# A change to a kernel

A Trainium2 kernel in Tile for eight cores. Each change is traced through the code before it is run; then its result is given, and at the end why.

## The inputs

From the reference program:

~~~python
kernel_name = 'mk_decoder_postln_d1_seqx_r8_79df36'
~~~

The reference program's inputs, by name, type and shape, before any split over the cores:

~~~text
x: bfloat16 [1, 1024, 128]
ctx_1024: bfloat16 [1, 6404, 128]
L0_attn_Wu: bfloat16 [128, 128]
L0_attn_bu: bfloat16 [128]
L0_attn_Wv: bfloat16 [128, 128]
L0_attn_bv: bfloat16 [128]
L0_attn_W1: bfloat16 [64, 64]
L0_attn_b1: bfloat16 [64]
L0_attn_W2: bfloat16 [64, 64]
L0_attn_b2: bfloat16 [64]
L0_attn_W3: bfloat16 [64, 128]
L0_attn_b3: bfloat16 [128]
L0_attn_Wo: bfloat16 [128, 128]
L0_attn_bo: bfloat16 [128]
L0_xattn_ln_l_w: bfloat16 [128]
L0_xattn_ln_l_b: bfloat16 [128]
L0_xattn_ln_c_w: bfloat16 [128]
L0_xattn_ln_c_b: bfloat16 [128]
L0_xattn_Wq: bfloat16 [128, 1024]
L0_xattn_Wkv: bfloat16 [128, 2048]
L0_xattn_Wo: bfloat16 [1024, 128]
L0_xattn_bo: bfloat16 [128]
L0_ffn_Wr: bfloat16 [8, 128]
L0_ffn_We: bfloat16 [8, 128, 128]
~~~

## The kernel

This version passes the check below. Parts that the changes do not touch are left out, as marked.

~~~python
import math
import ml_dtypes
import numpy as np
import concourse.bass as bass
import concourse.tile as tile
from concourse import mybir
from concourse.kernels.custom_comms.mesh import tile_mesh_einops_device
BF = mybir.dt.bfloat16
F32 = mybir.dt.float32
ACT = mybir.ActivationFunctionType
ALU = mybir.AluOpType
AX = mybir.AxisListType
ENG = mybir.EngineType
C8 = ("core_a", "core_b", "hbm")
GROUPS = [list(range(8))]
EPS = 1e-5
CAP = 385
E11 = float(np.exp(11.0))
EM11 = float(np.exp(-11.0))
RA, RB = 104, 96
def input_shard_spec():
    return {
        "L0_attn_Wu": (None, C8),
        "L0_attn_bu": (C8,),
        "L0_attn_Wv": (None, C8),
        "L0_attn_bv": (C8,),
        "L0_attn_W3": (None, C8),
        "L0_attn_b3": (C8,),
# ... lines 29 to 31 left out
def _tables():
    bf = ml_dtypes.bfloat16
    L, E = 1024, 64
    pos = np.arange(L, dtype=np.float64)[:, None]
    div = np.exp(np.arange(0, E, 2, dtype=np.float64) * -(math.log(10000.0) / E))
    pe = np.zeros((L, E))
    pe[:, 0::2] = np.sin(pos * div)
    pe[:, 1::2] = np.cos(pos * div)
    peT = pe.T.astype(np.float32)
    hi = peT.astype(bf)
    lo = (peT - hi.astype(np.float32)).astype(bf)
    pe_hl = np.concatenate([hi, lo], 0)
    th = np.pi * (2 * np.arange(128) + 1) / 256.0
    r = np.arange(128)
    t = np.arange(256)
    fwd = np.concatenate([np.cos(np.outer(r, th)), -np.sin(np.outer(r, th))], 1)
    inv = np.concatenate([np.cos(np.outer(th, t)), -np.sin(np.outer(th, t))], 1) / 128.0
    eye = np.eye(128)
    cen = eye - 1.0 / 128
    up = np.triu(np.ones((128, 128)), 1)
    sel = np.tile(np.eye(16), (8, 1))
    sel2 = np.zeros((128, 12))
    sel2[:24] = np.tile(np.eye(12), (2, 1))
    dec = np.exp(-0.01 * (np.arange(8)[None, :] * 128 + np.arange(128)[:, None])).astype(np.float32)
    ca = np.concatenate([eye, fwd], 1).astype(np.float32).astype(bf)
    cb = np.concatenate([inv, cen, up, sel, sel2], 1).astype(np.float32).astype(bf)
    return pe_hl, ca, cb, dec
def kernel(tc, ins, outs):
    nc = tc.nc
    out = outs[0]
    pe_np, ca_np, cb_np, dec_np = _tables()
    pe_d = nc.inline_tensor(pe_np, name="tab_pe")
    ca_d = nc.inline_tensor(ca_np, name="tab_ca")
    cb_d = nc.inline_tensor(cb_np, name="tab_cb")
    dec_d = nc.inline_tensor(dec_np, name="tab_dec")
    pid = nc.partition_id()
# ... lines 68 to 74 stand in the diff
        tc.psum_pool(name="psM", bufs=2) as psM,
        tc.manual_schedule(engines={ENG.PE, ENG.Activation, ENG.DVE}),
    ):
        def bank():
            return psM.tile([128, 512], F32, name="m", tag="m")
        def bankb():
            return psM.tile([128, 1024], BF, name="mb", tag="m")
        def sbank():
            return psS.tile([128, 2, 512], F32, name="S", tag="S")
        mm = nc.tensor.matmul
        V, A = nc.vector, nc.scalar
        pe = cp.tile([128, 1024], BF, name="pe")
        ca = cp.tile([128, 384], BF, name="ca")
        cb = cp.tile([128, 796], BF, name="cb")
        x_nat = cp.tile([128, 8, 128], BF, name="x_nat")
        cxa = cp.tile([RA, 4, 128], BF, name="cxa")
        cxb = cp.tile([RB, 4, 128], BF, name="cxb")
        cxt = cp.tile([4, 128], BF, name="cxt")
# ... lines 93 to 100 stand in the diff
        wkv = cp.tile([128, 2, 128], BF, name="wkv")
        wo2 = cp.tile([128, 128], BF, name="wo2")
        wr_n = cp.tile([8, 128], BF, name="wr_n")
        we = cp.tile([128, 8, 128], BF, name="we")
# ... lines 105 to 129 stand in the diff
        nc.sync.dma_start(wq[:], ins["L0_xattn_Wq"][:, :])
        nc.sync.dma_start(cxt[:], ctx[6400:6404, :])
        nc.sync.dma_start(wo2[:], ins["L0_xattn_Wo"][:, :])
        nc.gpsimd.dma_start(wr_n[:], ins["L0_ffn_Wr"][:, :])
        nc.gpsimd.dma_start(we[:], ins["L0_ffn_We"][:, :, :].rearrange("e d f -> d e f"))
        ident = ca[:, 0:128]
        fwd = ca[:, 128:384]
        inv = cb[:, 0:512]
        cen = cb[:, 512:640]
# ... lines 139 to 145 stand in the diff
        avg = cp.tile([128, 128], BF, name="avg")
        V.memset(avg[:], 1.0 / 128)
# ... lines 148 to 243 stand in the diff
            for w, src in ((0, vri), (1, vsw)):
                n = 8 - k
                t = wp.tile([128, 2, 8, 16], BF, name=f"t{w}{k}")
# ... lines 247 to 254 stand in the diff
            mm(pc, inv[:, ri * 256 : ri * 256 + 128], ys[:, ri], start=(ri == 0), stop=False, skip_group_check=True)
        for ri in range(2):
# ... lines 257 to 262 stand in the diff
            nc.tensor.transpose(pt[0:16, tb * 128 : tb * 128 + 128], yb[:, tb, :], ident)
        V.tensor_copy(ysend[:, 0:512], pt[0:16, 0:512])
        A.copy(ysend[:, 512:1024], pt[0:16, 512:1024])
        yT = cp.tile([128, 1024], BF, name="yT")
        tile_mesh_einops_device(tc, yT[:], ysend[:], repeat="R c n -> S (R c) n", replica_groups=GROUPS, stream="y")
# ... lines 268 to 274 stand in the diff
        colsb = cp.tile([128, 6], BF, name="colsb")
# ... lines 276 to 287 stand in the diff
        mm(pcol[:, 9:10], cen, colsb[:, 0:1], start=True, stop=True, skip_group_check=True)
        mm(pcol[:, 10:11], cen, colsb[:, 5:6], start=True, stop=True, skip_group_check=True)
        bcol = cp.tile([128, 8], F32, name="bcol")
# ... lines 291 to 300 stand in the diff
        def kv_mm(ci, pk, pvv):
            src, c, base = chunks[ci]
            flat = src[:].rearrange("p r s -> p (r s)")
            n = min(512, flat.shape[1] - c)
            mm(pk[:, 0:n], wkvf[:, 0, :], flat[:, c : c + n], start=True, stop=True)
            for i in range(n // 128):
                mm(pvv[:, i * 128 : i * 128 + 128], flat[:, c + i * 128 : c + i * 128 + 128], wkvf[:, 1, :], start=True, stop=True, skip_group_check=True)
            return base + c, n
        def kev(eng, o, n, pk):
            if eng is A:
                A.activation(kT[:, o : o + n], pk[:, 0:n], ACT.Identity, bias=b_k)
            else:
# ... lines 313 to 324 stand in the diff
            mm(dst, cen, xT[:, sl], start=True, stop=False)
            mm(dst, wo1[:], yT[:, sl], start=False, stop=False)
# ... lines 327 to 333 stand in the diff
        mm(pvar, avg[:], sq[:], start=True, stop=True)
        l2 = ep.tile([128, 256], F32, name="l2")
        A.activation(l2[:], pvar, ACT.Ln, bias=epsb[:, 1:2], scale=1.0 + EPS)
# ... lines 337 to 423 stand in the diff
                ps = bank()
                for w in range(2):
# ... lines 426 to 494 stand in the diff
                ts = slice(i * 128, i * 128 + 128)
                mm(lgp[:, 8 * i : 8 * i + 8], zh[:, ts], wrT[:], start=(i == 0), stop=False, skip_group_check=True)
                mm(lgp[:, 8 * i : 8 * i + 8], zl[:, ts], wrT[:], start=False, stop=True, skip_group_check=True)
# ... lines 498 to 557 stand in the diff
            nc.sync.dma_start(out[0, qs, :].rearrange("(a p) f -> p a f", p=128), ob[:])
        def qk(i):
            p, b = divmod(i, 25)
            S = psS.tile([128, 2, 2, NQ], F32, name="S", tag="S")
            for j in range(2):
                s0 = (b * 2 + j) * 128
                for c in range(2):
                    for h in range(2):
                        hs = slice(64 * h, 64 * h + 64)
                        mm(S[64 * c : 64 * c + 64, h, j, :], kT[hs, s0 + 64 * c : s0 + 64 * c + 64], qT[hs, p * NQ : p * NQ + NQ], start=True, stop=True, skip_group_check=True)
            return S
        ods = {0: None}
        def av(i):
            p, b = divmod(i, 25)
            if b == 0:
                ods[p] = psO.tile([128, 2, 2, NQ], F32, name="od")
            od, P = ods[p], Ps.pop(i)
            for j in range(2):
                s = b * 2 + j
                for oi in range(2):
                    for rh in range(2):
                        rs_ = slice(64 * rh, 64 * rh + 64)
                        for h in range(2):
                            w = vS[rs_, s, 64 * h : 64 * h + 64] if oi == 0 else ones[rs_, 0:64]
                            mm(od[64 * h : 64 * h + 64, rh, oi, :], w, P[rs_, h, j, :], start=(s == 0 and oi == 0), stop=(s == 49 and rh == 1), skip_group_check=True)
            if b == 24:
                ts = slice(32 * p, 32 * p + 4)
                for oi in range(2):
                    for h in range(2):
                        w = vT[ts, 64 * h : 64 * h + 64] if oi == 0 else ones[ts, 0:64]
                        mm(od[64 * h : 64 * h + 64, 0, oi, :], w, Pt[ts, h, :], start=False, stop=True, skip_group_check=True)
        def evac(p):
            od = ods[p]
            o1 = ep.tile([128, 2, NQ], F32, name="o1")
            V.tensor_copy(o1[:], od[:, 1])
# ... lines 593 to 604 stand in the diff
            V.tensor_scalar(P[:], P[:], E11, EM11, op0=ALU.min, op1=ALU.max)
# ... lines 606 to 636 stand in the diff
~~~

## The check

Each version is built for the chip and then run in the instruction-level simulator with its race detector on. The run must end, and the outputs must be finite and agree with the reference within bounds. A version can fail by a data race, a semaphore race, a deadlock, NaN or inf, wrong values, a read of memory that it has not written, or a refusal by the build. The simulator fills memory that was never written with NaN and refuses most reads of bytes that still belong to an earlier tile. Tile gives a tile its slot at its first write; tiles of one tag take their slots in the order in which the code first writes them, while other ready work may be reordered; a deadlock over slots is found when the kernel is built.

## Change 1, to the kernel above

~~~diff
--- before.py
+++ after.py
@@ -68,7 +68,7 @@
     with (
         tc.sbuf_pool(name="const", bufs=1) as cp,
         tc.sbuf_pool(name="work", bufs=1) as wp,
-        tc.sbuf_pool(name="ptile", bufs=5) as pp,
+        tc.sbuf_pool(name="ptile", bufs=7) as pp,
         tc.sbuf_pool(name="ep", bufs=2) as ep,
         tc.psum_pool(name="psS", bufs=2) as psS,
         tc.psum_pool(name="psO", bufs=1) as psO,
@@ -93,8 +93,9 @@
         w1 = cp.tile([128, 64], BF, name="w1")
         w2 = cp.tile([128, 64], BF, name="w2")
         w3 = cp.tile([128, 16], BF, name="w3")
+        b12 = cp.tile([128, 2], BF, name="b12")
         wuv = cp.tile([128, 32], BF, name="wuv")
-        row = cp.tile([1, 176 + 768], BF, name="row")
+        row = cp.tile([1, 48 + 768], BF, name="row")
         dec = cp.tile([128, 8], F32, name="dec")
         wo1 = cp.tile([128, 128], BF, name="wo1")
         wq = cp.tile([128, 128], BF, name="wq")
@@ -105,25 +106,27 @@
         ctx = ins["ctx_1024"][0]
         def rowload(eng, a, n, name):
             eng.dma_start(row[0:1, a : a + n], ins[name][:].unsqueeze(0))
-        nc.scalar.dma_start(pe[:], pe_d[:, :])
-        nc.sync.dma_start(ca[:], ca_d[:, :])
+        def dup(eng, dst, name, n):
+            eng.dma_start(dst, ins[name][:, :].unsqueeze(0).to_broadcast([2, 64, n]))
+        nc.sync.dma_start(cxa[:], ctx[bass.ds(pid * 800, 4 * RA), :].rearrange("(p j) d -> p j d", j=4))
+        dup(nc.scalar, w1[:], "L0_attn_W1", 64)
+        nc.sync.dma_start(pe[:], pe_d[:, :])
+        nc.scalar.dma_start(ca[:], ca_d[:, :])
         nc.sync.dma_start(x_nat[:], ins["x"][0].rearrange("(p a) d -> p a d", a=8))
-        nc.scalar.dma_start(w1[:], ins["L0_attn_W1"][:, :].unsqueeze(0).to_broadcast([2, 64, 64]))
-        rowload(nc.scalar, 0, 64, "L0_attn_b1")
-        nc.sync.dma_start(cxa[:], ctx[bass.ds(pid * 800, 4 * RA), :].rearrange("(p j) d -> p j d", j=4))
-        nc.scalar.dma_start(w2[:], ins["L0_attn_W2"][:, :].unsqueeze(0).to_broadcast([2, 64, 64]))
-        rowload(nc.gpsimd, 64, 64, "L0_attn_b2")
-        nc.scalar.dma_start(w3[:], ins["L0_attn_W3"][:, :].unsqueeze(0).to_broadcast([2, 64, 16]))
-        rowload(nc.gpsimd, 128, 16, "L0_attn_bu")
-        rowload(nc.gpsimd, 144, 16, "L0_attn_bv")
-        rowload(nc.gpsimd, 160, 16, "L0_attn_b3")
+        nc.scalar.dma_start(b12[:, 0:1], ins["L0_attn_b1"][:].unsqueeze(1).unsqueeze(0).to_broadcast([2, 64, 1]))
+        dup(nc.scalar, w2[:], "L0_attn_W2", 64)
+        nc.gpsimd.dma_start(b12[:, 1:2], ins["L0_attn_b2"][:].unsqueeze(1).unsqueeze(0).to_broadcast([2, 64, 1]))
+        rowload(nc.gpsimd, 0, 16, "L0_attn_bu")
+        rowload(nc.gpsimd, 16, 16, "L0_attn_bv")
+        rowload(nc.gpsimd, 32, 16, "L0_attn_b3")
         nc.sync.dma_start(wuv[:, 0:16], ins["L0_attn_Wu"][:, :])
         nc.sync.dma_start(wuv[:, 16:32], ins["L0_attn_Wv"][:, :])
+        dup(nc.sync, w3[:], "L0_attn_W3", 16)
         nc.gpsimd.dma_start(dec[:], dec_d[:, :])
+        nc.sync.dma_start(cxb[:], ctx[bass.ds(pid * 800 + 4 * RA, 4 * RB), :].rearrange("(p j) d -> p j d", j=4))
         nc.sync.dma_start(cb[:], cb_d[:, :])
-        nc.sync.dma_start(cxb[:], ctx[bass.ds(pid * 800 + 4 * RA, 4 * RB), :].rearrange("(p j) d -> p j d", j=4))
         for i, n in enumerate(["L0_attn_bo", "L0_xattn_ln_l_w", "L0_xattn_ln_l_b", "L0_xattn_ln_c_w", "L0_xattn_ln_c_b", "L0_xattn_bo"]):
-            rowload(nc.gpsimd, 176 + 128 * i, 128, n)
+            rowload(nc.gpsimd, 48 + 128 * i, 128, n)
         wkv_v = ins["L0_xattn_Wkv"][:, :].rearrange("d (g n) -> d g n", g=2)
         nc.sync.dma_start(wkv[:], wkv_v[:, :, bass.ds(pid * 128, 128)])
         nc.sync.dma_start(wo1[:], ins["L0_attn_Wo"][:, :])
@@ -139,7 +142,8 @@
         upm = cb[:, 640:768]
         sel = cb[:, 768:784]
         sel2 = cb[0:24, 784:796]
-        ones = cp.tile([128, 512], BF, name="ones")
+        A.preload_act_table_set("gelu_apprx_tanh_and_others")
+        ones = cp.tile([128, 128], BF, name="ones")
         V.memset(ones[:], 1.0)
         w3z = cp.tile([128, 2, 16], BF, name="w3z")
         V.memset(w3z[:], 0.0)
@@ -148,96 +152,101 @@
         epsb = cp.tile([128, 2], F32, name="epsb")
         V.memset(epsb[:, 0:1], EPS)
         V.memset(epsb[:, 1:2], EPS * EPS)
-        mhalf = cp.tile([128, 4], F32, name="mhalf")
+        mhalf = cp.tile([128, 16], F32, name="mhalf")
         V.memset(mhalf[:], -0.5)
+        econ = cp.tile([128, 2], F32, name="econ")
+        V.memset(econ[:], float(np.e))
         kTz = cp.tile([128, 4, 2, 128], BF, name="kTz")
-        V.memset(kTz[:], 0.0)
-        A.preload_act_table_set("gelu_apprx_tanh_and_others")
+        nc.gpsimd.memset(kTz[:], 0.0)
+        def cstat1(cx, mv, j, R):
+            st = ep.tile([R, 6], F32, name="bst")
+            V.bn_stats(st[:], cx[:, j, :])
+            V.bn_aggr(mv[:, j, :], st[:])
+        def prsqrt(o, i, R, n):
+            nc.gpsimd.tensor_scalar(o, i, EPS, None, op0=ALU.add)
+            nc.gpsimd.tensor_tensor(o, o, mhalf[0:R, 0:n], op=ALU.pow)
+        def crstd(mv, R, nm):
+            rs = wp.tile([R, 4], F32, name=f"crs{nm}")
+            prsqrt(rs[:], mv[:, :, 1], R, 4)
+            nm_ = wp.tile([R, 4], F32, name=f"cnm{nm}")
+            nc.gpsimd.tensor_tensor(nm_[:], mv[:, :, 0], rs[:], op=ALU.mult)
+            nc.gpsimd.tensor_scalar(nm_[:], nm_[:], -1.0, None, op0=ALU.mult)
+            return rs, nm_
+        def cnorm(cx, R, st, nm):
+            rs, nm_ = st
+            cn = wp.tile([R, 4, 128], BF, name=f"cn{nm}")
+            for j in range(4):
+                A.activation(cn[:, j, :], cx[:, j, :], ACT.Identity, bias=nm_[:, j : j + 1], scale=rs[:, j : j + 1])
+            return cn
+        cAa = cp.tile([128, 8, 4 * RA], BF, name="cAa")
+        cAb = cp.tile([128, 8, 4 * RB], BF, name="cAb")
+        cTa = cp.tile([128, 4 * RA], BF, name="cTa")
+        cTb = cp.tile([128, 4 * RB], BF, name="cTb")
+        def ctransp(cn, R, cT):
+            ps = bankb()
+            for j in range(4):
+                nc.tensor.transpose(ps[:, j * R : j * R + R], cn[:, j, :], ca[0:R, 0:R])
+            A.copy(cT[:], ps[:, 0 : 4 * R])
+        mva = wp.tile([RA, 4, 2], F32, name="mva")
+        mvb = wp.tile([RB, 4, 2], F32, name="mvb")
+        for j in range(4):
+            cstat1(cxa, mva, j, RA)
+        sta = crstd(mva, RA, "a")
+        b12f = cp.tile([128, 2], F32, name="b12f")
+        V.tensor_copy(b12f[:, 0:1], b12[:, 0:1])
         sc1 = sbank()
         for hf in range(2):
             hs = slice(64 * hf, 64 * hf + 64)
-            mm(sc1[hs, 0, :], w1[:], pe[:, hf * 512 : hf * 512 + 512], start=True, stop=False, skip_group_check=True)
+            mm(sc1[hs, 0, :], w1[:], pe[:, hf * 512 : hf * 512 + 512], start=True, stop=True, skip_group_check=True)
+        h1 = wp.tile([128, 512], BF, name="h1")
+        A.activation(h1[:], sc1[:, 0, :], ACT.Gelu_apprx_tanh, bias=b12f[:, 0:1])
+        xT = cp.tile([128, 1024], BF, name="xT")
+        xTv = xT[:].rearrange("d (p a) -> d a p", a=8)
+        px = [bankb(), bankb()]
+        pxv = [t[:, 0:512].rearrange("d (a p) -> d a p", a=4) for t in px]
+        for i in range(4):
+            nc.tensor.transpose(pxv[0][:, i, :], x_nat[:, i, :], ident)
+        V.tensor_copy(xTv[:, 0:4, :], pxv[0])
+        V.tensor_copy(b12f[:, 1:2], b12[:, 1:2])
         for hf in range(2):
             hs = slice(64 * hf, 64 * hf + 64)
-            mm(sc1[hs, 0, :], row[0:1, 0:64], ones[0:1, :], start=False, stop=True, skip_group_check=True)
-        h1 = wp.tile([128, 512], BF, name="h1")
-        A.activation(h1[:], sc1[:, 0, :], ACT.Gelu_apprx_tanh)
-        xT = cp.tile([128, 1024], BF, name="xT")
-        xTv = xT[:].rearrange("d (p a) -> d a p", a=8)
-        px = bankb()
-        for i in range(8):
-            nc.tensor.transpose(px[:, i * 128 : i * 128 + 128], x_nat[:, i, :], ident)
-        pxv = px[:].rearrange("d (a p) -> d a p", a=8)
-        V.tensor_copy(xTv[:, 0:4, :], pxv[:, 0:4, :])
-        A.copy(xTv[:, 4:8, :], pxv[:, 4:8, :])
-        def cstats(cx, R, nm):
-            mv = wp.tile([R, 4, 2], F32, name=f"mv{nm}")
-            for j in range(4):
-                st = ep.tile([R, 6], F32, name="bst")
-                V.bn_stats(st[:], cx[:, j, :])
-                V.bn_aggr(mv[:, j, :], st[:])
-            rs = wp.tile([R, 4], F32, name=f"crs{nm}")
-            nc.gpsimd.tensor_scalar(rs[:], mv[:, :, 1], EPS, None, op0=ALU.add)
-            nc.gpsimd.tensor_tensor(rs[:], rs[:], mhalf[0:R, :], op=ALU.pow)
-            return mv, rs
-        def cnorm(cx, R, mv, rs, nm):
-            cn = wp.tile([R, 4, 128], BF, name=f"cn{nm}")
-            for j in range(4):
-                V.tensor_scalar(cn[:, j, :], cx[:, j, :], mv[:, j, 0:1], rs[:, j : j + 1], op0=ALU.subtract, op1=ALU.mult)
-            return cn
-        mva, rsa = cstats(cxa, RA, "a")
-        for hf in range(2):
-            hs = slice(64 * hf, 64 * hf + 64)
-            mm(sc1[hs, 1, :], w2[hs, :], h1[hs, :], start=True, stop=False, skip_group_check=True)
-        for hf in range(2):
-            hs = slice(64 * hf, 64 * hf + 64)
-            mm(sc1[hs, 1, :], row[0:1, 64:128], ones[0:1, :], start=False, stop=True, skip_group_check=True)
+            mm(sc1[hs, 1, :], w2[hs, :], h1[hs, :], start=True, stop=True, skip_group_check=True)
         h2 = wp.tile([128, 512], BF, name="h2")
-        A.activation(h2[:], sc1[:, 1, :], ACT.Gelu_apprx_tanh)
-        A.preload_act_table_set("natural_log_exp_and_others")
+        for i in range(4, 8):
+            nc.tensor.transpose(pxv[1][:, i - 4, :], x_nat[:, i, :], ident)
+        V.tensor_copy(xTv[:, 4:8, :], pxv[1])
+        A.activation(h2[:], sc1[:, 1, :], ACT.Gelu_apprx_tanh, bias=b12f[:, 1:2])
         for hf in range(2):
             V.tensor_copy(w3z[64 * hf : 64 * hf + 64, hf, :], w3[64 * hf : 64 * hf + 64, :])
         sc2 = sbank()
         pu = sc2[:, 0, 0:256].rearrange("p (a c) -> p a c", a=8)
-        mm(pu, ones[0:1, 0:128], row[0:1, 128:160].unsqueeze(1).to_broadcast([1, 8, 32]), start=True, stop=False, skip_group_check=True)
+        ph = sc2[:, 0, 256:384].rearrange("p (a c) -> p a c", a=8)
+        mm(pu, ones[0:1, :], row[0:1, 0:32].unsqueeze(1).to_broadcast([1, 8, 32]), start=True, stop=False, skip_group_check=True)
+        mm(ph, ones[0:1, :], row[0:1, 32:48].unsqueeze(1).to_broadcast([1, 8, 16]), start=False, stop=False, skip_group_check=True)
         for tb in range(8):
             mm(pu[:, tb, :], xT[:, tb * 128 : tb * 128 + 128], wuv[:], start=False, stop=True, skip_group_check=True)
+        for tb in range(8):
+            mm(ph[:, tb, :], h2[:, (tb % 4) * 128 : (tb % 4) * 128 + 128], w3z[:, tb // 4, :], start=False, stop=True, skip_group_check=True)
         vb = wp.tile([128, 8, 16], BF, name="vb")
         V.tensor_copy(vb[:], pu[:, :, 16:32])
+        hd = wp.tile([128, 8, 16], BF, name="hd")
+        V.tensor_tensor(hd[:], ph, dec[:].unsqueeze(2).to_broadcast([128, 8, 16]), op=ALU.mult)
         ub = wp.tile([128, 8, 16], F32, name="ub")
+        A.copy(ub[:], pu[:, :, 0:16])
         def spectrum(bk, src):
             pv = bk.rearrange("p (b a c) -> p b a c", b=2, a=8)
             for ri in range(2):
                 mm(pv[:, ri], fwd[:, ri * 128 : ri * 128 + 128], src, start=True, stop=True, skip_group_check=True)
             return pv
         pv = spectrum(sc2[:, 1, 0:256], vb[:])
-        ph = sc2[:, 0, 256:384].rearrange("p (a c) -> p a c", a=8)
-        mm(ph, ones[0:1, 0:128], row[0:1, 160:176].unsqueeze(1).to_broadcast([1, 8, 16]), start=False, stop=False, skip_group_check=True)
-        for tb in range(8):
-            mm(ph[:, tb, :], h2[:, (tb % 4) * 128 : (tb % 4) * 128 + 128], w3z[:, tb // 4, :], start=False, stop=True, skip_group_check=True)
         vri = wp.tile([128, 2, 8, 16], BF, name="vri")
         vsw = wp.tile([128, 2, 8, 16], BF, name="vsw")
         V.tensor_copy(vri[:], pv)
+        pv = spectrum(sc2[:, 1, 256:512], hd[:])
+        hri = wp.tile([128, 2, 8, 16], BF, name="hri")
+        A.copy(hri[:], pv)
         V.tensor_scalar(vsw[:, 0], vri[:, 1], -1.0, None, op0=ALU.mult)
         V.tensor_copy(vsw[:, 1], vri[:, 0])
-        cna = cnorm(cxa, RA, mva, rsa, "a")
-        hd = wp.tile([128, 8, 16], BF, name="hd")
-        V.tensor_tensor(hd[:], ph, dec[:].unsqueeze(2).to_broadcast([128, 8, 16]), op=ALU.mult)
-        cAa = cp.tile([128, 8, 4 * RA], BF, name="cAa")
-        cAb = cp.tile([128, 8, 4 * RB], BF, name="cAb")
-        cTa = cp.tile([128, 4 * RA], BF, name="cTa")
-        cTb = cp.tile([128, 4 * RB], BF, name="cTb")
-        def ctransp(cn, R, cT, eng):
-            ps = bankb()
-            for j in range(4):
-                nc.tensor.transpose(ps[:, j * R : j * R + R], cn[:, j, :], ca[0:R, 0:R])
-            eng(cT[:], ps[:, 0 : 4 * R])
-        ctransp(cna, RA, cTa, A.copy)
-        tile_mesh_einops_device(tc, cAa[:], cTa[:], repeat="R p s -> S p R s", replica_groups=GROUPS, stream="c")
-        pv = spectrum(sc2[:, 1, 256:512], hd[:])
-        hri = wp.tile([128, 2, 8, 16], BF, name="hri")
-        V.tensor_copy(hri[:], pv)
-        A.copy(ub[:], pu[:, :, 0:16])
         py = bank()
         pyv = py[:, 0:256].rearrange("p (b a c) -> p b a c", b=2, a=8)
         for k in range(8):
@@ -247,8 +256,14 @@
                 hb = hri[:, w, k, :].unsqueeze(1).unsqueeze(1).to_broadcast([128, 2, n, 16])
                 V.tensor_tensor(t[:, :, 0:n, :], src[:, :, 0:n, :], hb, op=ALU.mult)
                 mm(pyv[:, :, k:8, :], ident, t[:, :, 0:n, :], start=(k == 0 and w == 0), stop=(k == 7 and w == 1), skip_group_check=True)
+        cna = cnorm(cxa, RA, sta, "a")
+        ctransp(cna, RA, cTa)
+        tile_mesh_einops_device(tc, cAa[:], cTa[:], repeat="R p s -> S p R s", replica_groups=GROUPS, stream="c")
+        A.preload_act_table_set("natural_log_exp_and_others")
         ys = wp.tile([128, 2, 8, 16], BF, name="ys")
         V.tensor_copy(ys[:], pyv)
+        cstat1(cxb, mvb, 0, RB)
+        cstat1(cxb, mvb, 1, RB)
         ps = bank()
         pc = ps[:, 0:128].rearrange("p (a c) -> p a c", a=8)
         for ri in range(2):
@@ -257,6 +272,9 @@
             mm(pc[:, 1:8, :], inv[:, ri * 256 + 128 : ri * 256 + 256], ys[:, ri, 0:7, :], start=False, stop=(ri == 1), skip_group_check=True)
         yb = wp.tile([128, 8, 16], BF, name="yb")
         V.tensor_tensor(yb[:], pc, ub[:], op=ALU.mult)
+        cstat1(cxb, mvb, 2, RB)
+        cstat1(cxb, mvb, 3, RB)
+        stb = crstd(mvb, RB, "b")
         ysend = wp.tile([16, 1024], BF, name="ysend")
         pt = bankb()
         for tb in range(8):
@@ -268,7 +286,7 @@
         sc3 = sbank()
         pcol = sc3[:, 0, 0:16]
         for i in range(6):
-            mm(pcol[:, i : i + 1], row[0:1, 176 + 128 * i : 304 + 128 * i], ones[0:1, 0:1], start=True, stop=True, skip_group_check=True)
+            mm(pcol[:, i : i + 1], row[0:1, 48 + 128 * i : 176 + 128 * i], ones[0:1, 0:1], start=True, stop=True, skip_group_check=True)
         cols = cp.tile([128, 6], F32, name="cols")
         V.tensor_copy(cols[:], pcol[:, 0:6])
         c_lw, c_cw = cols[:, 1:2], cols[:, 3:4]
@@ -276,12 +294,6 @@
         V.tensor_copy(colsb[:], pcol[:, 0:6])
         wkvf = cp.tile([128, 2, 128], BF, name="wkvf")
         V.tensor_scalar(wkvf[:], wkv[:], c_cw, None, op0=ALU.mult)
-        wqf = cp.tile([128, 128], BF, name="wqf")
-        V.tensor_scalar(wqf[:], wq[:], c_lw, 0.125, op0=ALU.mult, op1=ALU.mult)
-        wm = wp.tile([128, 1], F32, name="wm")
-        V.tensor_reduce(wm[:], wo1[:], axis=AX.X, op=ALU.add)
-        wmn = wp.tile([128, 128], BF, name="wmn")
-        V.tensor_scalar(wmn[:], avg[:], wm[:], -1.0, op0=ALU.mult, op1=ALU.mult)
         mm(pcol[:, 6:7], wq[:], colsb[:, 2:3], start=True, stop=True, skip_group_check=True)
         mm(pcol[:, 7:8], wkv[:, 0, :], colsb[:, 4:5], start=True, stop=True, skip_group_check=True)
         mm(pcol[:, 8:9], wkv[:, 1, :], colsb[:, 4:5], start=True, stop=True, skip_group_check=True)
@@ -291,10 +303,12 @@
         V.tensor_copy(bcol[:, 0:5], pcol[:, 6:11])
         V.tensor_scalar(bcol[:, 0:1], bcol[:, 0:1], 0.125, None, op0=ALU.mult)
         b_q, b_k, b_v, b_o1, b_o2, b_po = [bcol[:, i : i + 1] for i in range(6)]
-        mvb, rsb = cstats(cxb, RB, "b")
-        cnb = cnorm(cxb, RB, mvb, rsb, "b")
-        ctransp(cnb, RB, cTb, V.tensor_copy)
-        tile_mesh_einops_device(tc, cAb[:], cTb[:], repeat="R p s -> S p R s", replica_groups=GROUPS, stream="c")
+        wqf = cp.tile([128, 128], BF, name="wqf")
+        V.tensor_scalar(wqf[:], wq[:], c_lw, 0.125, op0=ALU.mult, op1=ALU.mult)
+        wm = wp.tile([128, 1], F32, name="wm")
+        V.tensor_reduce(wm[:], wo1[:], axis=AX.X, op=ALU.add)
+        wmn = wp.tile([128, 128], BF, name="wmn")
+        V.tensor_scalar(wmn[:], avg[:], wm[:], -1.0, op0=ALU.mult, op1=ALU.mult)
         kT = cp.tile([128, 6400], BF, name="kT")
         vS = cp.tile([128, 50, 128], BF, name="vS")
         chunks = [(cAa, c, 0) for c in range(0, 3328, 512)] + [(cAb, c, 3328) for c in range(0, 3072, 512)]
@@ -313,12 +327,22 @@
                 V.tensor_scalar(kT[:, o : o + n], pk[:, 0:n], b_k, None, op0=ALU.add)
         def vev(eng, o, n, pvv):
             (A.copy if eng is A else V.tensor_copy)(vS[:, o // 128 : (o + n) // 128, :], pvv[:, 0:n].rearrange("p (a c) -> p a c", c=128))
-        NPRE = 5
         od0 = psO.tile([128, 2, 512], F32, name="od")
-        for ci in range(NPRE):
-            o, n = kv_mm(ci, od0[:, 0, :], od0[:, 1, :])
-            kev(A, o, n, od0[:, 0, :])
-            vev(A, o, n, od0[:, 1, :])
+        kvb = [(od0[:, 0, :], od0[:, 1, :])]
+        kvn = [0]
+        def kv_pre(banks):
+            ci = kvn[0]
+            kvn[0] += 1
+            pk, pvv = banks if banks else (bank(), bank())
+            o, n = kv_mm(ci, pk, pvv)
+            kev(A, o, n, pk)
+            vev(V, o, n, pvv)
+        cnb = cnorm(cxb, RB, stb, "b")
+        kv_pre(kvb[0])
+        ctransp(cnb, RB, cTb)
+        tile_mesh_einops_device(tc, cAb[:], cTb[:], repeat="R p s -> S p R s", replica_groups=GROUPS, stream="c")
+        kv_pre(None)
+        kv_pre(kvb[0])
         x1 = cp.tile([128, 1024], F32, name="x1")
         qT = cp.tile([128, 1024], BF, name="qT")
         def zmm(dst, sl):
@@ -327,7 +351,7 @@
             mm(dst, wmn[:], yT[:, sl], start=False, stop=True)
         s0 = slice(0, 256)
         zt = sbank()
-        pz, pvar, pq = zt[:, 0, 0:256], zt[:, 1, 0:256], zt[:, 0, 256:512]
+        pz, pvar = zt[:, 0, 0:256], zt[:, 1, 0:256]
         zmm(pz, s0)
         sq = ep.tile([128, 256], BF, name="sq1")
         A.activation(sq[:], pz, ACT.Square, bias=b_o1)
@@ -337,87 +361,84 @@
         A.activation(l2[:], l2[:], ACT.Exp, scale=-0.5)
         lat = ep.tile([128, 256], BF, name="lat")
         V.scalar_tensor_tensor(lat[:], pz, b_o1, l2[:], op0=ALU.add, op1=ALU.mult)
+        pq0 = bank()
+        mm(pq0[:, 0:256], wqf[:], lat[:], start=True, stop=True)
         l1 = ep.tile([128, 256], F32, name="l1")
         A.activation(l1[:], pvar, ACT.Ln, bias=epsb[:, 0:1])
         A.activation(l1[:], l1[:], ACT.Exp, scale=-0.5)
-        pq0 = bank()
-        mm(pq0[:, 0:256], wqf[:], lat[:], start=True, stop=True)
         V.tensor_scalar(qT[:, s0], pq0[:, 0:256], b_q, None, op0=ALU.add)
         V.scalar_tensor_tensor(x1[:, s0], pz, b_o1, l1[:], op0=ALU.add, op1=ALU.mult)
+        kv_pre(kvb[0])
         wrT = cp.tile([128, 8], BF, name="wrT")
         vT = cp.tile([128, 128], BF, name="vT")
         Pt = cp.tile([128, 2, 256], BF, name="Pt")
-        ident32 = cp.tile([128, 128], F32, name="ident32")
         def bg_first():
-            for ci in range(NPRE, len(chunks)):
+            for ci in range(kvn[0], len(chunks)):
                 pk, pvv = bank(), bank()
                 o, n = kv_mm(ci, pk, pvv)
                 kev(V, o, n, pk)
-                yield
+                yield 1
                 vev(V, o, n, pvv)
-                yield
-            ps = bankb()
-            nc.tensor.transpose(ps[:, 0:8], wr_n[:], ca[0:8, 0:8])
-            V.tensor_copy(wrT[:], ps[:, 0:8])
+                yield 1
             st = ep.tile([4, 6], F32, name="bstt")
             mvt = wp.tile([4, 2], F32, name="mvt")
             V.bn_stats(st[:], cxt[:])
             V.bn_aggr(mvt[:], st[:])
             lt = wp.tile([4, 1], F32, name="lt")
-            A.activation(lt[:], mvt[:, 1:2], ACT.Ln, bias=epsb[0:4, 0:1])
-            A.activation(lt[:], lt[:], ACT.Exp, scale=-0.5)
+            prsqrt(lt[:], mvt[:, 1:2], 4, 1)
+            zs = wp.tile([128, 768], F32, name="zs")
+            sqr = wp.tile([128, 768], BF, name="sqr")
+            for c in range(3):
+                cs = slice(256 * c, 256 * c + 256)
+                ps = bank()
+                zmm(ps[:, 0:256], slice(256 + 256 * c, 512 + 256 * c))
+                yield 1
+                V.tensor_scalar(zs[:, cs], ps[:, 0:256], b_o1, None, op0=ALU.add)
+                V.tensor_tensor(sqr[:, cs], zs[:, cs], zs[:, cs], op=ALU.mult)
             cnt = wp.tile([4, 128], BF, name="cnt")
             V.tensor_scalar(cnt[:], cxt[:], mvt[:, 0:1], lt[:], op0=ALU.subtract, op1=ALU.mult)
-            yield
-            ps = bankb()
-            nc.tensor.transpose(ps[:, 0:4], cnt[:], ca[0:4, 0:4])
+            yield 1
+            ps = bank()
+            for b in range(6):
+                mm(ps[:, b : b + 1], sqr[:, 128 * b : 128 * b + 128], avg[:, 0:1], start=True, stop=True, skip_group_check=True)
+            psb = bankb()
+            nc.tensor.transpose(psb[:, 0:4], cnt[:], ca[0:4, 0:4])
+            nc.tensor.transpose(psb[:, 8:16], wr_n[:], ca[0:8, 0:8])
+            yield 1
+            rr = wp.tile([128, 12], F32, name="rr")
+            V.tensor_scalar(rr[:, 0:6], ps[:, 0:6], 1.0 + EPS, EPS * EPS, op0=ALU.mult, op1=ALU.add)
+            V.tensor_scalar(rr[:, 6:12], ps[:, 0:6], EPS, None, op0=ALU.add)
+            nc.gpsimd.tensor_tensor(rr[:], rr[:], mhalf[:, 0:12], op=ALU.pow)
             cTt = wp.tile([128, 4], BF, name="cTt")
-            V.tensor_copy(cTt[:], ps[:, 0:4])
-            yield
+            V.tensor_copy(cTt[:], psb[:, 0:4])
+            V.tensor_copy(wrT[:], psb[:, 8:16])
+            bvb = wp.tile([128, 1], BF, name="bvb")
+            V.tensor_copy(bvb[:], b_v)
+            yield 1
             ps = bank()
             mm(ps[:, 0:4], wkvf[:, 0, :], cTt[:], start=True, stop=True, skip_group_check=True)
+            mm(ps[:, 8:9], wo2[:], bvb[:], start=True, stop=True, skip_group_check=True)
             for p in range(4):
                 mm(ps[32 * p : 32 * p + 4, 128:256], cTt[:], wkvf[:, 1, :], start=True, stop=True, skip_group_check=True)
+            yield 1
             for p in range(4):
                 for h in range(2):
                     hs = slice(64 * h, 64 * h + 64)
                     V.tensor_scalar(kTz[hs, p, h, 32 * p : 32 * p + 4], ps[hs, 0:4], b_k[hs, :], None, op0=ALU.add)
+            V.tensor_copy(bcol[:, 5:6], ps[:, 8:9])
             for p in range(4):
                 V.tensor_copy(vT[32 * p : 32 * p + 4, :], ps[32 * p : 32 * p + 4, 128:256])
-            bvb = wp.tile([128, 1], BF, name="bvb")
-            V.tensor_copy(bvb[:], b_v)
-            yield
-            ps = bank()
-            mm(ps[:, 0:1], wo2[:], bvb[:], start=True, stop=True)
-            V.tensor_copy(bcol[:, 5:6], ps[:, 0:1])
-            zs = wp.tile([128, 768], F32, name="zs")
-            sqr = wp.tile([128, 768], BF, name="sqr")
-            for c in range(3):
-                ps = bank()
-                zmm(ps[:, 0:256], slice(256 + 256 * c, 512 + 256 * c))
-                yield
-                V.tensor_scalar(zs[:, 256 * c : 256 * c + 256], ps[:, 0:256], b_o1, None, op0=ALU.add)
-                V.tensor_tensor(sqr[:, 256 * c : 256 * c + 256], zs[:, 256 * c : 256 * c + 256], zs[:, 256 * c : 256 * c + 256], op=ALU.mult)
-            yield
-            ps = bank()
-            for b in range(6):
-                mm(ps[:, b : b + 1], sqr[:, 128 * b : 128 * b + 128], avg[:, 0:1], start=True, stop=True, skip_group_check=True)
-            yield
-            rr = wp.tile([128, 12], F32, name="rr")
-            V.tensor_scalar(rr[:, 0:6], ps[:, 0:6], 1.0 + EPS, EPS * EPS, op0=ALU.mult, op1=ALU.add)
-            V.tensor_scalar(rr[:, 6:12], ps[:, 0:6], EPS, None, op0=ALU.add)
-            A.activation(rr[:], rr[:], ACT.Ln)
-            A.activation(rr[:], rr[:], ACT.Exp, scale=-0.5)
-            yield
+            yield 2
             rhl = wp.tile([128, 24], BF, name="rhl")
             V.tensor_copy(rhl[:, 0:12], rr[:])
             V.tensor_tensor(rhl[:, 12:24], rr[:], rhl[:, 0:12], op=ALU.subtract)
-            yield
+            yield 1
             ps = bankb()
             nc.tensor.transpose(ps[0:24, 0:128], rhl[:], ident)
+            yield 1
             rT = wp.tile([24, 128], BF, name="rT")
             V.tensor_copy(rT[:], ps[0:24, 0:128])
-            yield
+            yield 1
             latr = wp.tile([128, 768], BF, name="latr")
             for c in range(3):
                 cs = slice(256 * c, 256 * c + 256)
@@ -426,69 +447,77 @@
                     for b in range(2):
                         k = 6 * w + 2 * c + b
                         mm(ps[:, w * 256 + b * 128 : w * 256 + b * 128 + 128], sel2[:, k : k + 1].to_broadcast([24, 128]), rT[:], start=True, stop=True, skip_group_check=True)
-                yield
+                yield 1
                 V.tensor_tensor(latr[:, cs], zs[:, cs], ps[:, 0:256], op=ALU.mult)
                 V.tensor_tensor(x1[:, 256 + 256 * c : 512 + 256 * c], zs[:, cs], ps[:, 256:512], op=ALU.mult)
-                yield
+                yield 1
                 ps = bank()
                 mm(ps[:, 0:256], wqf[:], latr[:, cs], start=True, stop=True)
-                yield
+                yield 1
                 V.tensor_scalar(qT[:, 256 + 256 * c : 512 + 256 * c], ps[:, 0:256], b_q, None, op0=ALU.add)
+                if c == 0:
+                    yield 1
+            yield 1
             ps = bank()
             pst = ps[:].rearrange("k (h q) -> k h q", h=2)
             for h in range(2):
                 for p in range(4):
                     mm(pst[:, h, :], kTz[:, p, h, :], qT[:, 256 * p : 256 * p + 256], start=(p == 0), stop=(p == 3), skip_group_check=True)
-            yield
+            yield 2
             A.activation(Pt[:], pst, ACT.Exp)
-            yield
+            yield 2
             V.tensor_scalar(Pt[:], Pt[:], E11, EM11, op0=ALU.min, op1=ALU.max)
         masks = cp.tile([128, 8, 8], BF, name="masks")
         NQ = 256
         def epilogue(p, os, last):
+            G = V if last else nc.gpsimd
             qs = slice(p * NQ, p * NQ + NQ)
             ld = ep.tile([128, NQ], F32, name="ld")
+            on = ep.tile([128, NQ], BF, name="on")
             if last:
                 A.activation(ld[:], os[:, 1, :], ACT.Ln)
                 A.activation(ld[:], ld[:], ACT.Exp, scale=-1.0)
+                V.tensor_tensor(on[:], os[:, 0, :], ld[:], op=ALU.mult)
             else:
-                for g in range(2):
-                    V.reciprocal(ld[:, g * 128 : g * 128 + 128], os[:, 1, g * 128 : g * 128 + 128])
-                    yield
-            on = ep.tile([128, NQ], BF, name="on")
-            V.tensor_tensor(on[:], os[:, 0, :], ld[:], op=ALU.mult)
-            yield
+                for g in range(4):
+                    gs = slice(g * 64, g * 64 + 64)
+                    V.reciprocal(ld[:, gs], os[:, 1, gs])
+                    yield 1
+                V.tensor_tensor(on[:], os[:, 0, :], ld[:], op=ALU.mult)
+                yield 1
             ps = bank()
             mm(ps[:, 0:NQ], wo2[:], on[:], start=True, stop=True)
-            yield
+            yield 1
             pout = ep.tile([128, NQ], BF, name="pout")
             V.tensor_scalar(pout[:], ps[:, 0:NQ], b_po, None, op0=ALU.add)
             rs = ep.tile([128, NQ], BF, name="rs")
             tile_mesh_einops_device(tc, rs[:], pout[:], rearrange="R (S a) n -> S (R a) n", replica_groups=GROUPS, stream="y")
-            for _ in range(4):
-                yield
+            yield 4
             ps = bank()
             mm(ps[0:16, 0:NQ], sel, rs[:], start=True, stop=True)
-            yield
+            yield 1
             a16 = ep.tile([16, NQ], BF, name="a16")
             V.tensor_copy(a16[:], ps[0:16, 0:NQ])
             at = ep.tile([128, NQ], BF, name="at")
             tile_mesh_einops_device(tc, at[:], a16[:], repeat="R c n -> S (R c) n", replica_groups=GROUPS, stream="y")
-            for _ in range(3):
-                yield
+            yield 4
             ps = bank()
             mm(ps[:, 0:NQ], cen, at[:], start=True, stop=True)
-            yield
+            yield 1
             zc = ep.tile([128, NQ], F32, name="zc")
             V.scalar_tensor_tensor(zc[:], ps[:, 0:NQ], b_o2, x1[:, qs], op0=ALU.add, op1=ALU.add)
+            yield 1
             zh = ep.tile([128, NQ], BF, name="zh")
             V.tensor_copy(zh[:], zc[:])
-            yield
             zl = ep.tile([128, NQ], BF, name="zl")
             V.tensor_tensor(zl[:], zc[:], zh[:], op=ALU.subtract)
             sq = ep.tile([128, NQ], BF, name="sq2")
-            V.tensor_tensor(sq[:], zh[:], zh[:], op=ALU.mult)
-            yield
+            if last:
+                A.activation(sq[:], zc[:], ACT.Square)
+            else:
+                yield 1
+                V.tensor_tensor(sq[:], zh[:], zh[:], op=ALU.mult)
+            yield 1
             ps = bank()
             lgp = ps[:, 256:274]
             for i in range(2):
@@ -498,60 +527,81 @@
                 mm(lgp[:, 16 + i : 17 + i], sq[:, ts], avg[:, 0:1], start=False, stop=True, skip_group_check=True)
                 mm(ps[:, ts], zh[:, ts], ident, start=False, stop=False, skip_group_check=True)
                 mm(ps[:, ts], zl[:, ts], ident, start=False, stop=True, skip_group_check=True)
-            yield
+            yield 1
             lg = ep.tile([128, 18], F32, name="lg")
             V.tensor_copy(lg[:], lgp)
             rsd = ep.tile([128, 2], F32, name="rsd")
-            A.activation(rsd[:], lg[:, 16:18], ACT.Ln, bias=epsb[:, 0:1])
-            A.activation(rsd[:], rsd[:], ACT.Exp, scale=-0.5)
+            if last:
+                A.activation(rsd[:], lg[:, 16:18], ACT.Ln, bias=epsb[:, 0:1])
+                A.activation(rsd[:], rsd[:], ACT.Exp, scale=-0.5)
+            else:
+                prsqrt(rsd[:], lg[:, 16:18], 128, 2)
             lgv = lg[:, 0:16].rearrange("p (a e) -> p a e", a=2)
             m8 = ep.tile([128, 2, 8], F32, name="m8")
             for i in range(2):
                 V.max(m8[:, i, :], lgv[:, i, :])
             mk = masks[:, 2 * p : 2 * p + 2, :]
             V.tensor_tensor(mk, lgv, m8[:, :, 1:2].to_broadcast([128, 2, 8]), op=ALU.is_ge)
-            wt = ep.tile([128, 2, 8], F32, name="wt")
-            V.tensor_tensor(wt[:], lgv, m8[:, :, 0:1].to_broadcast([128, 2, 8]), op=ALU.subtract)
-            yield
-            V.tensor_tensor(wt[:], wt[:], rsd[:].unsqueeze(2).to_broadcast([128, 2, 8]), op=ALU.mult)
-            A.activation(wt[:], wt[:], ACT.Exp)
-            acc = ep.tile([128, 2, 128], F32, name="acc")
-            for i in range(2):
-                V.tensor_scalar(acc[:, i, :], ps[:, 128 * i : 128 * i + 128], rsd[:, i : i + 1], None, op0=ALU.mult)
+            yield 1
+            mk1 = ep.tile([128, 2, 8], F32, name="mk1")
+            V.tensor_tensor(mk1[:], lgv, m8[:, :, 0:1].to_broadcast([128, 2, 8]), op=ALU.is_ge)
+            dm = ep.tile([128, 2], F32, name="dm")
+            G.tensor_tensor(dm[:], m8[:, :, 1], m8[:, :, 0], op=ALU.subtract)
+            G.tensor_tensor(dm[:], dm[:], rsd[:], op=ALU.mult)
+            if last:
+                A.activation(dm[:], dm[:], ACT.Exp)
+            else:
+                G.tensor_tensor(dm[:], econ[:], dm[:], op=ALU.pow)
             pp_ = ps[:, 288:304].rearrange("p (a e) -> p a e", a=2)
             mm(pp_, upm, mk, start=False, stop=False, skip_group_check=True)
             for j in range(2 * p):
-                mm(pp_, ones[:, 0:128], masks[:, j : j + 1, :].to_broadcast([128, 2, 8]), start=False, stop=False, skip_group_check=True)
-            mm(pp_[:, 1, :], ones[:, 0:128], masks[:, 2 * p, :], start=False, stop=True, skip_group_check=True)
-            yield
-            V.tensor_tensor(wt[:], wt[:], mk, op=ALU.mult)
+                mm(pp_, ones[:], masks[:, j : j + 1, :].to_broadcast([128, 2, 8]), start=False, stop=False, skip_group_check=True)
+            mm(pp_[:, 1, :], ones[:], masks[:, 2 * p, :], start=False, stop=True, skip_group_check=True)
+            yield 1
+            kp = ep.tile([128, 2, 8], F32, name="kp")
+            V.scalar_tensor_tensor(kp[:], pp_, float(CAP) - 0.5, mk, op0=ALU.is_lt, op1=ALU.mult)
+            acc = ep.tile([128, 2, 128], F32, name="acc")
+            V.tensor_copy(acc[:], ps[:, 0:256].rearrange("p (a f) -> p a f", a=2))
+            yield 3
             dn = ep.tile([128, 2], F32, name="dn")
-            V.tensor_reduce(dn[:], wt[:], axis=AX.X, op=ALU.add)
+            V.tensor_scalar(dn[:], dm[:], 1.0, None, op0=ALU.add)
             V.reciprocal(dn[:], dn[:])
-            V.tensor_tensor(dn[:], dn[:], rsd[:], op=ALU.mult)
-            V.tensor_tensor(wt[:], wt[:], dn[:].unsqueeze(2).to_broadcast([128, 2, 8]), op=ALU.mult)
-            V.scalar_tensor_tensor(wt[:], pp_, float(CAP) - 0.5, wt[:], op0=ALU.is_lt, op1=ALU.mult)
+            V.tensor_scalar(dm[:], dn[:], -1.0, 1.0, op0=ALU.mult, op1=ALU.add)
+            V.tensor_tensor(dn[:], dn[:], dm[:], op=ALU.subtract)
+            wt = ep.tile([128, 2, 8], F32, name="wt")
+            V.tensor_tensor(wt[:], mk1[:], dn[:].unsqueeze(2).to_broadcast([128, 2, 8]), op=ALU.mult)
+            V.tensor_tensor(wt[:], wt[:], dm[:].unsqueeze(2).to_broadcast([128, 2, 8]), op=ALU.add)
+            V.tensor_tensor(wt[:], wt[:], kp[:], op=ALU.mult)
+            for g in range(2):
+                pxs = [bank(), bank()]
+                for i in range(2):
+                    mm(pxs[i][:], zh[:, i * 128 : i * 128 + 128], we[:, g * 4 : g * 4 + 4, :].rearrange("d e f -> d (e f)"), start=True, stop=True)
+                yield 1
+                for e in range(4):
+                    for i in range(2):
+                        V.scalar_tensor_tensor(
+                            acc[:, i, :], pxs[i][:, e * 128 : e * 128 + 128], wt[:, i, g * 4 + e : g * 4 + e + 1], acc[:, i, :], op0=ALU.mult, op1=ALU.add
+                        )
+                    if e < 3:
+                        yield 1
+            yield 1
+            mv2 = ep.tile([128, 2, 2], F32, name="mv2")
+            sts = [ep.tile([128, 6], F32, name=f"bst2{i}") for i in range(2)]
             for i in range(2):
-                for g in range(2):
-                    px_ = bank()
-                    mm(px_[:], zh[:, i * 128 : i * 128 + 128], we[:, g * 4 : g * 4 + 4, :].rearrange("d e f -> d (e f)"), start=True, stop=True)
-                    yield
-                    for e in range(4):
-                        V.scalar_tensor_tensor(
-                            acc[:, i, :], px_[:, e * 128 : e * 128 + 128], wt[:, i, g * 4 + e : g * 4 + e + 1], acc[:, i, :], op0=ALU.mult, op1=ALU.add
-                        )
-                        if e == 1:
-                            yield
-            yield
-            mv2 = ep.tile([128, 2, 2], F32, name="mv2")
+                V.bn_stats(sts[i][:], acc[:, i, :])
             for i in range(2):
-                st = ep.tile([128, 6], F32, name="bst2")
-                V.bn_stats(st[:], acc[:, i, :])
-                V.bn_aggr(mv2[:, i, :], st[:])
+                V.bn_aggr(mv2[:, i, :], sts[i][:])
+            yield 1
             rs3 = ep.tile([128, 2], F32, name="rs3")
-            A.activation(rs3[:], mv2[:, :, 1], ACT.Ln, bias=epsb[:, 0:1])
-            A.activation(rs3[:], rs3[:], ACT.Exp, scale=-0.5)
-            yield
+            G.tensor_tensor(rs3[:], mv2[:, :, 1], rsd[:], op=ALU.mult)
+            G.tensor_tensor(rs3[:], rs3[:], rsd[:], op=ALU.mult)
+            if last:
+                A.activation(rs3[:], rs3[:], ACT.Ln, bias=epsb[:, 0:1])
+                A.activation(rs3[:], rs3[:], ACT.Exp, scale=-0.5)
+            else:
+                prsqrt(rs3[:], rs3[:], 128, 2)
+            G.tensor_tensor(rs3[:], rs3[:], rsd[:], op=ALU.mult)
+            yield 3
             ob = ep.tile([128, 2, 128], BF, name="ob")
             for i in range(2):
                 V.tensor_scalar(ob[:, i, :], acc[:, i, :], mv2[:, i, 0:1], rs3[:, i : i + 1], op0=ALU.subtract, op1=ALU.mult)
@@ -593,12 +643,19 @@
             os = ep.tile([128, 2, NQ], F32, name="os")
             V.tensor_tensor(os[:], od[:, 0], o1[:], op=ALU.add)
             return os
-        N = 100
+        N, LAG = 100, 3
         Ss = {0: qk(0), 1: qk(1)}
         Ps = {}
-        bgs = [bg_first()]
+        bgs = [[bg_first(), 0]]
         pending = []
         hold = False
+        def av_next():
+            k = pending.pop(0)
+            av(k)
+            if k % 25 == 24:
+                p = k // 25
+                return p, evac(p)
+            return None
         for i in range(N):
             P = pp.tile([128, 2, 2, NQ], BF, name="P")
             A.activation(P[:], Ss.pop(i)[:], ACT.Exp)
@@ -606,31 +663,33 @@
             Ps[i] = P
             if i + 2 < N:
                 Ss[i + 2] = qk(i + 2)
-            if i >= 1:
-                pending.append(i - 1)
+            if i >= LAG:
+                pending.append(i - LAG)
             if hold:
                 hold = False
             else:
-                while pending:
-                    k = pending.pop(0)
-                    av(k)
-                    if k % 25 == 24:
-                        p = k // 25
-                        bgs.append(epilogue(p, evac(p), False))
-                        hold = True
+                for _ in range(2):
+                    if pending:
+                        done = av_next()
+                        if done:
+                            bgs.append([epilogue(*done, False), i + 2])
+                            hold = True
+                            break
+            n = 0
+            for b in list(bgs):
+                while n < (2 if i < 14 else 1) and b[1] <= i:
+                    try:
+                        w = next(b[0])
+                        b[1] = i + w if w > 1 else i
+                        n += 1
+                    except StopIteration:
+                        bgs.remove(b)
                         break
-            for _ in range(2 if i < 25 or i % 25 >= 18 else 1):
-                while bgs:
-                    try:
-                        next(bgs[0])
-                        break
-                    except StopIteration:
-                        bgs.pop(0)
+        pending += range(N - LAG, N)
+        while bgs:
+            for _ in bgs.pop(0)[0]:
+                pass
         while pending:
-            av(pending.pop(0))
-        av(N - 1)
-        while bgs:
-            for _ in bgs.pop(0):
-                pass
-        for _ in epilogue(3, evac(3), True):
+            done = av_next()
+        for _ in epilogue(*done, True):
             pass
~~~

### Trace

1. Hunks in order.
 - Pools: `ptile` goes from 5 to 7 slots of 2 KiB each.
 - Constants: new `b12`; `row` shrinks to 816 columns and its offsets shift by −128.
 - Loads: reordered, with a `dup` helper.
 - Setup: `ones` becomes 128 wide, `mhalf` 16 wide, `econ` is new, and `kTz` is cleared on gpsimd.
 - Front end: biases become per-partition activation biases (`b12f`); `px` becomes two tiles of tag "m"; `ph` moves earlier; the `cn` normalisation moves to ScalarE.
 - `kv_pre` replaces the `NPRE` loop.
 - `bg_first`: reordered; yields now carry a weight.
 - `epilogue`: two-expert weights; gpsimd power for rsqrt; `pxs` takes two banks.
 - Main loop: `LAG` 3, a list of `[generator, ready]`, and a new step budget.

2. Space. `ptile` grows by 4096 bytes per partition, `ones` gives back 768 and `row` 256. The large constants (`kT` and `vS` 12800 each, `cAa` 6656, `cAb` 6144, `x1` 4096, `pe` 2048, `we` 2048) are nowhere near the roughly 208 KiB per partition that the Trainium skill's SBUF page gives as usable. Space is no issue.

3. Row offsets. `bu` is at 0:16, `bv` at 16:32, `b3` at 32:48, and the six rows start at 48+128i. The reads are `row[0:1, 0:32]`, `32:48` and `48 + 128 * i : 176 + 128 * i`. They match, and 48+768 = 816 is the allocated width.

4. Are the new gpsimd operands legal? `prsqrt` takes `mv[:, :, 1]`, `lg[:, 16:18]`, `mvt` and `rs3`, all in SBUF; `rr` is filled from PSUM by V before the gpsimd `pow`. `dm` is built from `m8`, `rsd` and `econ`, all in SBUF. No PSUM operand reaches gpsimd, so the PSUM page's rule that it cannot touch PSUM is respected.

5. Accumulation in `sc2` bank 0. `pu` opens with `start=True`; `ph` uses `start=False` on disjoint columns 256:384. The first flag clears the whole bank's bits, so `ph` overwrites first and then accumulates. The order `pu` ones, `ph` ones, then the blocks keeps this. In `sc1`, the two halves write different partition quadrants with `start=True`, so neither clears the other.

6. New `wt`. With `dm` = exp of the scaled gap, `dn` = 1/(1+dm) is the top weight; `dm` becomes 1−dn, then `dn` becomes dn−dm, so the top expert gets dn+dm and the second dm, masked by `kp`. `rs3` uses var·rsd²+EPS and multiplies by rsd, which is consistent with an unscaled `acc`. The algebra holds.

7. How many chunks remain for `bg_first`? `chunks` has 7 (0..3072) plus 6, so 13. `kv_pre` is called four times, so `kvn[0]` is 4 when the generator body starts. `range(4, 13)` is 9 chunks, two yields each: yields 1 to 18.

8. The remaining yields of `bg_first`:
 - three `zmm` pieces: 19, 20, 21;
 - after `cnt`: 22; after the transposes: 23; after `rr` to `bvb`: 24; after the tail products: 25;
 - after `kTz`/`vT`, `yield 2`: 26;
 - `rhl` 27, transpose 28, `rT` 29;
 - c=0: 30, 31, 32, and 33 from `if c == 0`; c=1: 34, 35, 36; c=2: 37, 38, 39;
 - `yield 1`: 40;
 - `pst` products, `yield 2`: 41;
 - `A.activation(Pt[:], pst, ACT.Exp)`, `yield 2`: 42;
 - clamp of `Pt`, end.

9. When do these steps run? The budget is `while n < (2 if i < 14 else 1) and b[1] <= i`. Trips i=0..12 run two each: steps 1,2 at i=0, steps 25,26 at i=12. Step 26 returns 2, so `b[1] = 14` and i=13 runs none. From i=14 there is one per trip: step 27 at 14, step 33 at 20, step 37 at 24, step 40 at 27, step 41 at 28. Step 41 returns 2, so step 42 runs at i=30 and the clamp at i=32.

10. Does `qk` meet its inputs? `qk(25)` is issued at i=23 and reads `qT[:, 256:512]`, written in step 33 at i=20. `kT` at trip i needs 256·(i+3) keys; four chunks are done beforehand and one more is finished each trip, so i=5 needs 2048, which the first four cover. `vS` is completed by i=8, while `av` lags by three. These reads follow their writers.

11. Does `av` meet its inputs at the end of a head group? `pending.append(i - LAG)` adds 24 at i=27. At that point one element is pending per trip, so `av_next` calls `av(24)` in trip 27, before the generator steps of that trip. In it `b == 24` and the code runs `mm(od[64 * h : 64 * h + 64, 0, oi, :], w, Pt[ts, h, :], start=False, stop=True, ...)` with `ts = slice(0, 4)`. `vT` was written in step 26 at i=12, so that operand is sound. `Pt` has one producer, the exp in step 42, emitted at i=30, three trips later. No memset or other printed line writes `Pt`.

12. Can the scheduler move the read behind the write? PE, Activation and DVE are under `manual_schedule`, and dependencies are drawn from program order: a read ahead of a write gives the later write a wait on the read, never the reverse. The old loop ran two steps per trip up to i=25 in one queue, and its shorter generator reached `Pt` before `av(24)` at i=25. Here the 14-trip limit plus the idle trips after `yield 2` push it late. `evac(0)` follows at once in trip 27, so `od` is consumed with that contribution.

13. Slots of tag "m". `pst` is held from i=28 to i=30. `epilogue(0)` is ready at 29 and its first steps are reciprocals, without a bank. Its long waits (`yield 4`, `yield 3`) follow the last read of each bank: `acc` and `kp` drain `ps` before `yield 3`. No slot cycle appears before trip 27.

14. Weighing: the early `Pt` read is certain on every schedule, since it is emission order. The bytes have never been written, and the tile does not even have its slot yet. The forecast is a read of unwritten memory, met at the tail matmul of the first group; NaN in `od` would only be its consequence.

Verdict before the run: it reads memory that it has not written, or goes out of bounds (chance of passing: 4 in 100).

### Result

The version read memory that it had not written, or went out of bounds.

~~~text
concourse.bass_interp.WorkerFailure: Worker process crashed during simulation: 1 (exit code 1), 2 (exit code 1), 3 (exit code 1), 4 (exit code 1), 5 (exit code 1), 6 (exit code 1), 7 (exit code 1), 8 (exit code 1)
Worker 1 raised RuntimeError: Attempt to read data for sbuf tensor Pt_492 (id: 100) accessed memory that's uninitialized
(The other workers' errors are in this exception's `raised`, and on stderr.)
~~~

## Trying a fix

Step 11 found this fault: the message's `Pt_492` is the tile `Pt`, read by `av(24)` in trip 27 before its exp, which steps 8 and 9 place at trip 30. With the lag and the place of the generator steps kept, a repair must emit exp and clamp by trip 26; the 14-trip budget limit is the faulty line.

~~~diff
--- before.py
+++ after.py
@@ -678,5 +678,5 @@
             n = 0
             for b in list(bgs):
-                while n < (2 if i < 14 else 1) and b[1] <= i:
+                while n < (2 if i < 22 else 1) and b[1] <= i:
                     try:
                         w = next(b[0])
~~~

Two steps per trip continue from step 27 at i=14 to steps 39 and 40 at i=20. Step 41 then runs at i=21, the exp at i=23 and the clamp at i=25, two trips before `av(24)`. `bg_first` ends before `epilogue(0)` exists, so their banks of tag "m" cannot interleave. No tile is added. The remaining risk is a fault in the later epilogues, such as their collectives or numerics, which the early stop hid. Chance of passing: 86 in 100.

The patched version passed the check.

The pass confirms that `Pt` is now written before `av(24)`; the patched version was not run on a chip. The patch cures the fault by moving its writers earlier, with no check loosened. It gives up the thinner pacing of trips 14 to 21. Emitting the exp and clamp stays tied to a yield count, so forcing them out before the `b == 24` branch would be a sturdier place.

## Why change 1 failed

The deciding rule comes from the code's program order: a read emitted ahead of a tile's only writers cannot receive their data. Before the change nothing but the pacing protected these lines: two steps per trip put the exp at i=18 and the clamp at i=19, against `av(24)` at i=25. On hardware the values would probably be wrong too, for the first block of 256 queries, through the four tail keys (inferred, not run).

The trace in hindsight. The forecast was right, by the true cause. Step 11 decided it, resting on the counts of steps 7 to 9, which recount correctly.

Two statements in step 11 need correcting. It speaks of a "head group", but `p` counts blocks of `NQ` = 256 queries; the heads are counted by `h`. It also says "No memset or other printed line writes `Pt`", and that it has "one producer". `V.tensor_scalar(Pt[:], Pt[:], E11, EM11, ...)` writes it as well, at i=32, which is still after i=27.

The patched version's pass supports steps 3 to 6, and step 10 for `kT` and `vS`, in the simulator. It paces the generator's work after its step 27 differently, so it does not test the trips given for `qT` in step 10 or for `pst` in step 13. The failing version was itself built, so no slot deadlock was found in it. The pass showed no second fault behind the first.

To carry over. When background work is paced by a per-trip step budget, count the yields to the last write that each tile's first read needs, and compare its place with the place where that read is emitted, by trip and by order within the trip, including idle trips from weighted yields and the new lag.
